# A change to a kernel

A Trainium2 kernel in Tile for eight cores. Each change is traced through the code before it is run; then its result is given, and at the end why.

## The reference

~~~python
import numpy as np
import jax
import jax.numpy as jnp
def _softmax(x, axis=-1):
    return jax.nn.softmax(x, axis=axis)
def _gelu(x):
    return jax.nn.gelu(x, approximate=True)
def _silu(x):
    return jax.nn.silu(x)
def _sigmoid(x):
    return jax.nn.sigmoid(x)
def _layernorm(x, axis=-1, eps=1e-05):
    m = jnp.mean(x, axis=axis, keepdims=True)
    v = jnp.var(x, axis=axis, keepdims=True)
    return (x - m) / jnp.sqrt(v + eps)
def _scatter_add(tgt, idx, src, axis=0):
    return tgt.at[idx].add(src)
def _segment_sum(src, seg, n):
    return jax.ops.segment_sum(src, seg, n)
kernel_name = 'mk_xattn_ffn_d1_seqx_r8_f5614c'
def setup_float32(seed: int=0):
    np.random.seed(seed)
    _w = jnp.asarray
    def _rec_inputs():
        import jax
        import jax.numpy as jnp
        _rk = jax.random.key(0)
        x = -0.0003929 + 0.9999 * jax.random.normal(jax.random.fold_in(_rk, 1), (4, 256, 256), jnp.float32)
        _lenS = 256 - jax.random.randint(jax.random.fold_in(_rk, 7), (4,), 0, max(1, 256 // 4) + 1, jnp.int32)
        _lenS2 = 256 - jax.random.randint(jax.random.fold_in(_rk, 8), (4,), 0, max(1, 256 // 4) + 1, jnp.int32)
        _ctx_2048P = jax.random.normal(jax.random.fold_in(_rk, 11), (4, 16, 256), jnp.float32)
        _ctx_2048c = jax.random.dirichlet(jax.random.fold_in(_rk, 511), 0.3 * jnp.ones((16,), jnp.float32), (4, 256))
        _ctx_2048t = jnp.einsum('bsk,bkd->bsd', _ctx_2048c, _ctx_2048P)
        _ctx_2048t = _ctx_2048t * jax.lax.rsqrt(jnp.mean(jnp.square(_ctx_2048t)) + 1e-12) * 0.953939
        ctx_2048 = -0.000514642 + 1.00011 * (_ctx_2048t + 0.3 * jax.random.normal(jax.random.fold_in(_rk, 611), (4, 256, 256), jnp.float32))
        return (x, ctx_2048)
    x, ctx_2048 = _rec_inputs()
    def _L0_xattn_setup():
        import jax, jax.numpy as jnp
        import numpy as np
        DIM = 256
        NHEADS = 32
        HEAD_DIM = DIM // NHEADS
        EPS = 1e-06
        def _rmsnorm(t):
            return t * jax.lax.rsqrt(jnp.mean(t * t, axis=-1, keepdims=True) + EPS)
        key = jax.random.key(0)
        kx, kc, kq, kk, kv = jax.random.split(key, 5)
        x = jax.random.normal(kx, (2, 512, DIM), dtype=jnp.float32)
        context = jax.random.normal(kc, (2, 64, DIM), dtype=jnp.float32)
        std = 0.02
        Wq = jax.random.normal(kq, (DIM, DIM), dtype=jnp.float32) * std
        Wk = jax.random.normal(kk, (DIM, DIM), dtype=jnp.float32) * std
        Wv = jax.random.normal(kv, (DIM, DIM), dtype=jnp.float32) * std
        return {'x': x, 'context': context, 'Wq': Wq, 'Wk': Wk, 'Wv': Wv}
    _L0_xattn_all = _L0_xattn_setup()
    _L0_xattn_in = {k: v for k, v in _L0_xattn_all.items() if k in ('Wq', 'Wk', 'Wv')}
    del _L0_xattn_all
    def _L0_ffn_setup():
        import jax, jax.numpy as jnp
        import numpy as np
        B, S, H = (2, 256, 256)
        I = 512
        E = 8
        TOP_K = 4
        key = jax.random.key(0)
        k0, k1, k2, k3, k4 = jax.random.split(key, 5)
        scale = 0.02
        return {'hidden_states': jax.random.normal(k0, (B, S, H), dtype=jnp.float32), 'router_w': jax.random.normal(k1, (H, E), dtype=jnp.float32) * scale, 'w1': jax.random.normal(k2, (E, H, I), dtype=jnp.float32) * scale, 'w2': jax.random.normal(k3, (E, I, I), dtype=jnp.float32) * scale, 'w3': jax.random.normal(k4, (E, I, H), dtype=jnp.float32) * scale}
    _L0_ffn_all = _L0_ffn_setup()
    _L0_ffn_in = {k: v for k, v in _L0_ffn_all.items() if k in ('router_w', 'w1', 'w2', 'w3')}
    del _L0_ffn_all
    return {'x': x, 'ctx_2048': ctx_2048, 'L0_xattn_Wq': _L0_xattn_in['Wq'], 'L0_xattn_Wk': _L0_xattn_in['Wk'], 'L0_xattn_Wv': _L0_xattn_in['Wv'], 'L0_ffn_router_w': _L0_ffn_in['router_w'], 'L0_ffn_w1': _L0_ffn_in['w1'], 'L0_ffn_w2': _L0_ffn_in['w2'], 'L0_ffn_w3': _L0_ffn_in['w3']}
def reference_float32(x, ctx_2048, L0_xattn_Wq, L0_xattn_Wk, L0_xattn_Wv, L0_ffn_router_w, L0_ffn_w1, L0_ffn_w2, L0_ffn_w3):
    import jax
    import jax.numpy as jnp
    def _L0_xattn_ref(x, context, Wq, Wk, Wv):
        import jax, jax.numpy as jnp
        import numpy as np
        DIM = 256
        NHEADS = 32
        HEAD_DIM = DIM // NHEADS
        EPS = 1e-06
        def _rmsnorm(t):
            return t * jax.lax.rsqrt(jnp.mean(t * t, axis=-1, keepdims=True) + EPS)
        b, n, _ = x.shape
        m = context.shape[1]
        q = x @ Wq.T
        k_raw = context @ Wk.T
        v_raw = context @ Wv.T
        q = q.reshape(b, n, NHEADS, HEAD_DIM).transpose(0, 2, 1, 3)
        kv = jnp.concatenate([k_raw, v_raw], axis=-1)
        kv = kv.reshape(b, m, NHEADS, HEAD_DIM, 2)
        k = kv[..., 0].transpose(0, 2, 1, 3)
        v = kv[..., 1].transpose(0, 2, 1, 3)
        q = _rmsnorm(q)
        k = _rmsnorm(k)
        scale = HEAD_DIM ** (-0.5)
        scores = jnp.einsum('bhnd,bhmd->bhnm', q, k) * scale
        attn = jax.nn.softmax(scores, axis=-1)
        out = jnp.einsum('bhnm,bhmd->bhnd', attn, v)
        return out.transpose(0, 2, 1, 3).reshape(b, n, NHEADS * HEAD_DIM)
    def _L0_ffn_ref(hidden_states, router_w, w1, w2, w3):
        import jax, jax.numpy as jnp
        import numpy as np
        B, S, H = (2, 256, 256)
        I = 512
        E = 8
        TOP_K = 4
        b, s, h = hidden_states.shape
        x = hidden_states.reshape(-1, h)
        T = x.shape[0]
        router_logits = x @ router_w
        router_probs = jax.nn.softmax(router_logits, axis=-1)
        top_k_probs, top_k_idx = jax.lax.top_k(router_probs, TOP_K)
        top_k_probs = top_k_probs / jnp.sum(top_k_probs, axis=-1, keepdims=True)
        gates = jnp.zeros((T, E), dtype=x.dtype)
        gates = gates.at[jnp.arange(T)[:, None], top_k_idx].add(top_k_probs)
        h1 = jax.nn.silu(jnp.einsum('th,ehi->eti', x, w1))
        h2 = jax.nn.silu(jnp.einsum('eti,eij->etj', h1, w2))
        out_e = jnp.einsum('etj,ejh->eth', h2, w3)
        out = jnp.einsum('eth,te->th', out_e, gates)
        return out.reshape(b, s, h)
    x = x + _L0_xattn_ref(_layernorm(x, axis=-1), ctx_2048, L0_xattn_Wq, L0_xattn_Wk, L0_xattn_Wv)
    x = x + _L0_ffn_ref(_layernorm(x, axis=-1), L0_ffn_router_w, L0_ffn_w1, L0_ffn_w2, L0_ffn_w3)
    return x
_drawn_inputs = setup_float32
def setup_float32(seed=0):
    import zlib
    import numpy as np
    out = dict(_drawn_inputs(seed))
    spreads = {}
    factors = {'L0_ffn_router_w': 8.0, 'L0_ffn_w1': 6.723, 'L0_ffn_w2': 6.649, 'L0_ffn_w3': 6.636}
    for name, (base, spread) in spreads.items():
        noise = np.random.default_rng([zlib.crc32(name.encode()), seed]).standard_normal(out[name].shape)
        drawn = base * np.exp(spread * noise) if base else spread * noise
        out[name] = jnp.asarray(drawn.astype(out[name].dtype))
    for name, factor in factors.items():
        out[name] = (out[name] * factor).astype(out[name].dtype)
    return out
def setup_inputs():
    return {k: jnp.asarray(v).astype(jnp.bfloat16) for k, v in setup_float32(0).items()}
def reference(**inputs):
    out = reference_float32(**{k: v.astype(jnp.float32) for k, v in inputs.items()})
    return jax.tree.map(lambda v: v.astype(jnp.bfloat16), out)
~~~

## The kernel

This version passes the check below.

~~~python
import concourse.bass as bass
import concourse.tile as tile
from concourse import libnrt, mybir
from contextlib import ExitStack
F32 = mybir.dt.float32
BF16 = mybir.dt.bfloat16
AF = mybir.ActivationFunctionType
ALU = mybir.AluOpType
AX = mybir.AxisListType
ET = mybir.EngineType
def input_shard_spec():
    return {
        "x": (("core_a", "core_b"), "hbm", None),
        "ctx_2048": (("core_a", "core_b"), None, None),
    }
def kernel(tc, ins, outs):
    nc = tc.nc
    out = outs[0]
    x_d, ctx_d = ins["x"], ins["ctx_2048"]
    wq_d, wk_d, wv_d = ins["L0_xattn_Wq"], ins["L0_xattn_Wk"], ins["L0_xattn_Wv"]
    rw_d = ins["L0_ffn_router_w"]
    w1_d, w2_d, w3_d = ins["L0_ffn_w1"], ins["L0_ffn_w2"], ins["L0_ffn_w3"]
    E = 8
    S = lambda i: slice(i * 128, (i + 1) * 128)
    with ExitStack() as st:
        cp = st.enter_context(tc.tile_pool(name="const", bufs=1))
        wp = st.enter_context(tc.tile_pool(name="work", bufs=2))
        psS = st.enter_context(tc.tile_pool(name="psS", bufs=2, space=bass.MemoryType.PSUM))
        psW = st.enter_context(tc.tile_pool(name="psW", bufs=3, space=bass.MemoryType.PSUM))
        psD = st.enter_context(tc.tile_pool(name="psD", bufs=1, space=bass.MemoryType.PSUM))
        st.enter_context(tc.manual_schedule(engines={ET.PE, ET.Activation, ET.DVE, ET.SP, ET.Pool}))
        x_s = cp.tile([128, 256], BF16, name="x_s")
        ctx_s = cp.tile([128, 2, 256], BF16, name="ctx_s")
        wk_s = cp.tile([128, 2, 256], BF16, name="wk_s")
        wq_s = cp.tile([128, 2, 256], BF16, name="wq_s")
        wvT = cp.tile([128, 2, 256], BF16, name="wvT")
        rw_s = cp.tile([128, 2, 8], BF16, name="rw_s")
        nc.sync.dma_start(out=x_s[:], in_=x_d[0, :, :])
        nc.sync.dma_start(out=ctx_s[:], in_=ctx_d[0, :, :].rearrange("(c p) d -> p c d", p=128))
        nc.sync.dma_start(out=wk_s[:], in_=wk_d[:, :].rearrange("(p s) d -> p s d", s=2))
        nc.sync.dma_start(out=wq_s[:], in_=wq_d[:, :].rearrange("(c p) d -> p c d", p=128))
        nc.sync.dma_start_transpose(out=wvT[:], in_=wv_d[:, :])
        nc.sync.dma_start(out=rw_s[:], in_=rw_d[:, :].rearrange("(c p) e -> p c e", p=128))
        w1_s = [cp.tile([128, 2, 512], BF16, name=f"w1_{e}") for e in range(E)]
        w2_s = [cp.tile([128, 4, 512], BF16, name=f"w2_{e}") for e in range(E)]
        w3_s = [cp.tile([128, 4, 256], BF16, name=f"w3_{e}") for e in range(E)]
        w_sb, w_dr = {1: w1_s, 2: w2_s, 3: w3_s}, {1: w1_d, 2: w2_d, 3: w3_d}
        for k, e in ([(1, e) for e in range(6)] + [(2, e) for e in range(4)] + [(2, 4), (1, 6), (1, 7), (2, 5), (3, 0), (2, 6), (3, 1), (2, 7)]
                     + [(3, e) for e in range(2, 8)]):
            nc.sync.dma_start(out=w_sb[k][e][:], in_=w_dr[k][e, :, :].rearrange("(c p) i -> p c i", p=128))
        nc.scalar.preload_act_table_set("natural_log_exp_and_others")
        warm = cp.tile([128, 512], BF16, name="warm")
        ones_b = cp.tile([128, 128], BF16, name="ones_b")
        eps6 = cp.tile([128, 1], F32, name="eps6")
        ident = cp.tile([128, 128], BF16, name="ident")
        b0 = cp.tile([128, 16, 8], BF16, name="b0")
        blk = cp.tile([128, 16, 8], BF16, name="blk")
        nc.vector.memset(ones_b[:], 1.0)
        nc.vector.memset(warm[:], 0.0)
        nc.vector.memset(eps6[:], 1e-6)
        eps_hi = 1.046875 * 2.0 ** -20
        epsr = cp.tile([64, 256], BF16, name="epsr")
        nc.gpsimd.memset(epsr[0:32, :], eps_hi / 32)
        nc.gpsimd.memset(epsr[32:64, :], (1e-6 - eps_hi) / 32)
        nc.gpsimd.memset(b0[:], 0.125)
        nc.gpsimd.affine_select(b0[:], b0[:], pattern=[[-8, 16], [0, 8]], compare_op=ALU.is_ge, fill=0.0, base=0, channel_multiplier=1)
        nc.gpsimd.affine_select(blk[:], b0[:], pattern=[[8, 16], [0, 8]], compare_op=ALU.is_ge, fill=0.0, base=7, channel_multiplier=-1)
        nc.gpsimd.affine_select(ident[:], ones_b[:], pattern=[[-1, 128]], compare_op=ALU.is_equal, fill=0.0, base=0, channel_multiplier=1)
        mask = cp.tile([128, 8, 64], BF16, name="mask")
        blk8 = cp.tile([128, 8, 1], BF16, name="blk8")
        nc.vector.tensor_tensor(blk8[:], blk[:, 0:8, 0:1], blk[:, 8:16, 0:1], op=ALU.add)
        nc.vector.tensor_scalar(mask[:], blk8[:].to_broadcast([128, 8, 64]), 8.0, None, op0=ALU.mult)
        ebase = cp.tile([128, 8], F32, name="ebase")
        every = cp.tile([128, 7, 256], BF16, name="every")
        mhalf = cp.tile([128, 1], F32, name="mhalf")
        vaug = cp.tile([128, 2, 34, 9], BF16, name="vaug")
        def keep_warm(n, cols=128, where=(psD, "d")):
            wps = where[0].tile([128, 512], F32, tag=where[1], name="wps")
            for _ in range(n):
                nc.tensor.matmul(wps[:, 0:cols], lhsT=warm[:, 0:128], rhs=warm[:, 0:cols], start=True, stop=True)
        def tposes(dst, blocks, eng, ps=None):
            n = len(blocks[0])
            if ps is None:
                ps = psW.tile([128, 2, n * 128], BF16, tag="w", name="ps_t")
            for ic in range(2):
                for oc in range(n):
                    nc.tensor.transpose(ps[:, ic, S(oc)], blocks[ic][oc], ident[:])
            if eng == "v":
                nc.vector.tensor_copy(dst, ps[:])
            else:
                nc.scalar.copy(dst, ps[:])
        wqT = cp.tile([128, 2, 256], BF16, name="wqT")
        xcT = cp.tile([128, 2, 128], BF16, name="xcT")
        stt = wp.tile([128, 6], F32, name="st_a")
        mv = wp.tile([128, 2], F32, name="mv_a")
        xc = wp.tile([128, 256], BF16, name="xc")
        ev = wp.tile([128, 1], F32, name="ev")
        evd = cp.tile([128, 128], BF16, name="evd")
        ctxT = cp.tile([128, 2, 256], BF16, name="ctxT")
        wkTe = cp.tile([128, 2, 128], BF16, name="wkTe")
        wkTo = cp.tile([128, 2, 128], BF16, name="wkTo")
        nc.gpsimd.memset(vaug[:, :, 0:32, 8:9], 1.0)
        nc.gpsimd.memset(vaug[:, :, 32:34, :], 0.0)
        nc.gpsimd.memset(ebase[:], 2.718281828459045)
        nc.gpsimd.memset(mhalf[:], -0.5)
        p_s = [cp.tile([128, 17, 64], BF16, name=f"p_s{k}") for k in range(3)]
        for k in range(3):
            nc.gpsimd.memset(p_s[k][:, 16, :], 0.0)
        both = cp.tile([128, 128], BF16, name="both")
        attb = [cp.tile([128, 8, 2, 8], BF16, name=f"attb{k}") for k in range(2)]
        for k in range(2):
            nc.gpsimd.memset(attb[k][:], 0.0)
        nc.gpsimd.memset(every[:], 0.0)
        keep_warm(19)
        nc.vector.bn_stats(stt[:], x_s[:])
        nc.vector.bn_aggr(mv[:], stt[:])
        nc.vector.tensor_scalar(xc[:], x_s[:], mv[:, 0:1], None, op0=ALU.subtract)
        tposes(ctxT[:], [[ctx_s[:, oc, S(ic)] for oc in range(2)] for ic in range(2)], "v")
        tposes(wkTe[:], [[wk_s[:, 0, S(ic)]] for ic in range(2)], "a")
        tposes(xcT[:], [[xc[:, S(ic)]] for ic in range(2)], "v")
        tposes(wqT[:, :, S(0)], [[wq_s[:, 0, S(ic)]] for ic in range(2)], "a", psD.tile([128, 2, 128], BF16, tag="d", name="wq_ps"))
        nc.vector.tensor_scalar(ev[:], mv[:, 1:2], 1e-5, 1e-6, op0=ALU.add, op1=ALU.mult)
        nc.vector.tensor_scalar(evd[:], ident[:], ev[:, 0:1], None, op0=ALU.mult)
        kT_ps = [psS.tile([128, 256], F32, tag="s", name="kT_ps")[:], None]
        tposes(wqT[:, :, S(1)], [[wq_s[:, 1, S(ic)]] for ic in range(2)], "v", psS.tile([128, 2, 128], BF16, tag="s", name="wq_ps"))
        blk2 = blk[:].rearrange("p a b -> p (a b)")
        qT_ps = [None, None]
        kT = cp.tile([128, 2, 256], BF16, name="kT")
        qn = [None, None]
        qT_ps[0] = psS.tile([128, 128], F32, tag="s", name="qT_ps")[:]
        def rows(t, ic, s):
            return t[:, ic, :].rearrange("p (o s) -> p s o", s=2)[:, s, :]
        def qproj(oc):
            if oc == 1:
                qT_ps[1] = psW.tile([128, 128], F32, tag="w", name="qT_ps")[:]
            for ic in range(2):
                nc.tensor.matmul(qT_ps[oc], lhsT=wqT[:, ic, S(oc)], rhs=xcT[:, ic, :], start=ic == 0, stop=ic == 1)
        def kproj(oc):
            if oc == 1:
                kT_ps[1] = psD.tile([128, 256], F32, tag="d", name="kT_ps")[:]
            for ic in range(2):
                nc.tensor.matmul(kT_ps[oc], lhsT=(wkTe[:, ic, :], rows(wvT, ic, 0))[oc], rhs=ctxT[:, ic, :], start=ic == 0, stop=ic == 1)
        def square(ps, n):
            sq = wp.tile([128, n], BF16, name="sq", bufs=4)
            nc.scalar.activation(sq[:], ps, AF.Square)
            return sq
        def meansq(sq, n, q, ps=None):
            ms = psW.tile([128, n], F32, tag="w", name="ms") if ps is None else ps
            nc.tensor.matmul(ms[:], lhsT=blk2, rhs=sq[:], start=True, stop=not q)
            if q:
                nc.tensor.matmul(ms[:], lhsT=ones_b[:], rhs=evd[:], start=False, stop=True)
            return ms
        def lnx(ms, n, q):
            ln = wp.tile([128, n], F32, name="ln", bufs=4)
            if q:
                nc.scalar.activation(ln[:], ms[:], AF.Ln)
            else:
                nc.scalar.activation(ln[:], ms[:], AF.Ln, bias=eps6[:, 0:1])
            return ln
        def expx(ln, n):
            rs = wp.tile([128, n], F32, name="rr", bufs=4)
            nc.scalar.activation(rs[:], ln[:], AF.Exp, scale=-0.5)
            return rs
        def qnorm(oc, rq):
            qn[oc] = cp.tile([128, 1, 128], BF16, name=f"qn{oc}")
            nc.vector.scalar_tensor_tensor(qn[oc][:, 0, :], qT_ps[oc], 8.0 ** -0.5, rq, op0=ALU.mult, op1=ALU.mult)
        qbd = [None] * 8
        def blockdiag(i, eng=nc.vector):
            half, u = divmod(i, 4)
            oc, g = divmod(u, 2)
            qbd[i] = wp.tile([128, 4, 64], BF16, name="qbd", bufs=8)
            eng.tensor_tensor(qbd[i][:], qn[oc][:, :, 64 * half:64 * half + 64].to_broadcast([128, 4, 64]), mask[:, 4 * g:4 * g + 4, :], op=ALU.mult)
        kproj(0)
        sq_k0 = square(kT_ps[0], 256)
        qproj(0)
        sq_q0 = square(qT_ps[0], 128)
        qm = cp.tile([128, 4, 64], F32, name="qm")
        nc.vector.tensor_tensor(qm[:], qT_ps[0][:, 0:64].unsqueeze(1).to_broadcast([128, 4, 64]), mask[:, 0:4, :], op=ALU.mult)
        qproj(1)
        sq_q1 = square(qT_ps[1], 128)
        ms_k0 = meansq(sq_k0, 256, False)
        ln_k0 = lnx(ms_k0, 256, False)
        ms_q0 = meansq(sq_q0, 128, True)
        ln_q0 = lnx(ms_q0, 128, True)
        kproj(1)
        ms_1 = psW.tile([128, 384], F32, tag="w", name="ms")
        nc.tensor.matmul(ms_1[:, 0:128], lhsT=blk2, rhs=sq_q1[:], start=True, stop=False)
        nc.tensor.matmul(ms_1[:, 0:128], lhsT=ones_b[:], rhs=evd[:], start=False, stop=True)
        nc.tensor.matmul(ms_1[:, 128:384], lhsT=ones_b[0:64, :], rhs=epsr[:], start=True, stop=False)
        keep_warm(5, 128, (psW, "w"))
        sq_k1 = square(kT_ps[1], 256)
        rq0 = expx(ln_q0, 128)
        rk0 = expx(ln_k0, 256)
        qbd[0] = wp.tile([128, 4, 64], BF16, name="qbd", bufs=8)
        nc.vector.scalar_tensor_tensor(qbd[0][:], qm[:], 8.0 ** -0.5, rq0[:, 0:64].unsqueeze(1).to_broadcast([128, 4, 64]), op0=ALU.mult, op1=ALU.mult)
        nc.vector.tensor_tensor(kT[:, 0, :], kT_ps[0], rk0[:], op=ALU.mult)
        qnorm(0, rq0[:])
        nc.gpsimd.tensor_tensor(both[:, 0:64], ident[:, 0:64], ident[:, 64:128], op=ALU.add)
        nc.gpsimd.tensor_copy(both[:, 64:128], both[:, 0:64])
        nc.tensor.matmul(ms_1[:, 128:384], lhsT=blk2, rhs=sq_k1[:], start=False, stop=True)
        tposes(wkTo[:], [[wk_s[:, 1, S(ic)]] for ic in range(2)], "v")
        r_1 = expx(lnx(ms_1, 384, True), 384)
        blockdiag(1)
        qnorm(1, r_1[:, 0:128])
        for i in range(4, 8):
            blockdiag(i, nc.gpsimd)
        s_ps = [None] * 8
        o_ps = {}
        P = (slice(0, 64), slice(64, 128))
        def score(i):
            oc = i % 4 // 2
            s_ps[i] = psS.tile([128, 2, 2, 4, 64], F32, tag="s", name="s_ps")
            for kc in range(2):
                for ab in range(2):
                    nc.tensor.matmul(s_ps[i][:, ab, kc, :, :], lhsT=kT[P[ab], oc, S(kc)], rhs=qbd[i][P[ab], :, :], start=True, stop=True)
        def probs(i):
            nc.scalar.activation(p_s[i % 3][:, 0:16, :].rearrange("p a t -> p (a t)"), s_ps[i][:].rearrange("p a k j t -> p (a k j t)"), AF.Exp)
        def pv(i, n=3):
            half, u = divmod(i, 4)
            oc, g = divmod(u, 2)
            if half == 1:
                if g == 0:
                    o_ps[half, oc] = psW.tile([128, 8, 2, 9], F32, tag="w", name="o_ps")
                for ab in range(2):
                    for j in range(0, 4, 2):
                        h = 8 * ab + 4 * g + j
                        for kc in range(2):
                            b = 8 * ab + 4 * kc + j
                            w = p_s[i % 3][:, b:b + 2, :]
                            nc.tensor.matmul(o_ps[half, oc][:, h // 2, :, :], lhsT=w.rearrange("p a t -> p (a t)"), rhs=vaug[:, kc, 16 * oc + h:16 * oc + h + 2, :], start=kc == 0, stop=kc == 1)
                return
            o_ps[i] = psW.tile([128, 2, 4, 27], F32, tag="w", name="o_ps")
            for ab in range(2):
                for j in range(4):
                    h = 8 * ab + 4 * g + j
                    for kc in range(2):
                        b = 8 * ab + 4 * kc + j
                        w = p_s[i % 3][:, b:b + 2, :]
                        nc.tensor.matmul(o_ps[i][:, ab, j, 0:9 * n], lhsT=w.rearrange("p a t -> p (a t)"), rhs=vaug[:, kc, 16 * oc + h:16 * oc + h + n, :], start=kc == 0, stop=kc == 1)
        acc = cp.tile([128, 256], F32, name="acc")
        st_b = cp.tile([128, 4, 6], F32, name="st_b")
        mv_b = cp.tile([128, 2], F32, name="mv_b")
        rs_b = cp.tile([128, 1], F32, name="rs_b")
        ve_b = cp.tile([128, 1], F32, name="ve_b")
        yn = cp.tile([128, 256], BF16, name="yn")
        ynf = cp.tile([128, 256], F32, name="ynf")
        yc = cp.tile([128, 256], BF16, name="yc")
        ylo = cp.tile([128, 256], BF16, name="ylo")
        ynT = cp.tile([128, 2, 128], BF16, name="ynT")
        yloT = cp.tile([128, 2, 128], BF16, name="yloT")
        def heads_b(pt):
            o = o_ps[1, pt]
            rden = [wp.tile([128, 8], F32, name="rden_b", bufs=4) for _ in P]
            for s, p in enumerate(P):
                nc.vector.reciprocal(rden[s][p, :], o[p, :, s, 8])
            for s, p in enumerate(P):
                nc.vector.tensor_tensor(attb[pt][p, :, s, :], o[p, :, s, 0:8], rden[s][p, :].unsqueeze(2).to_broadcast([64, 8, 8]), op=ALU.mult)
        def join_b(pt, pool):
            ps = pool[0].tile([128, 128], F32, tag=pool[1], name="ps_b")
            nc.tensor.matmul(ps[:], lhsT=both[:], rhs=attb[pt][:].rearrange("p h s d -> p (h s d)"), start=True, stop=True)
            return ps
        def finish_b(ps):
            p = P[1]
            for pt in range(2):
                nc.vector.tensor_tensor(acc[p, S(pt)], ps[pt][p, :], x_s[p, S(pt)], op=ALU.add)
            for pt in range(2):
                nc.vector.bn_stats(st_b[p, pt, :], acc[p, S(pt)])
                if pt == 0:
                    nc.vector.tensor_scalar(st_b[p, 0, 2:3], st_b[p, 0, 2:3], 256 * 1e-5, None, op0=ALU.add)
        def finish_unit(i):
            p = P[0]
            o = o_ps[i]
            rden = wp.tile([128, 2, 4], F32, name="rden_u")
            att = wp.tile([128, 2, 4, 8], F32, name="att_u")
            nc.vector.reciprocal(rden[p], o[p, :, :, 8])
            yield
            nc.vector.tensor_tensor(att[p], o[p, :, :, 0:8], rden[p].unsqueeze(3).to_broadcast([64, 2, 4, 8]), op=ALU.mult)
            yield
            ac, xs = (t[p, S(i // 2)].rearrange("p (a g f) -> p a g f", a=2, g=2)[:, :, i % 2, :] for t in (acc, x_s))
            nc.vector.tensor_tensor(ac, att[p].rearrange("p a j d -> p a (j d)"), xs, op=ALU.add)
            yield
            nc.vector.bn_stats(st_b[p, i, :], ac)
            if i == 0:
                nc.vector.tensor_scalar(st_b[p, 0, 2:3], st_b[p, 0, 2:3], 256 * 1e-5, None, op0=ALU.add)
            yield
        def stats(half):
            p = P[half]
            nc.vector.bn_aggr(mv_b[p, :], st_b[p, 0:4 - 2 * half, :].rearrange("p a b -> p (a b)"))
            nc.gpsimd.tensor_tensor(rs_b[p, :], mv_b[p, 1:2], mhalf[p, :], op=ALU.pow)
            nc.vector.tensor_scalar(yc[p, :], acc[p, :], mv_b[p, 0:1], None, op0=ALU.subtract)
        def normalize(half):
            p = P[half]
            nc.vector.tensor_scalar(yn[p, :], yc[p, :], rs_b[p, 0:1], None, op0=ALU.mult)
        def transpose_half(half):
            p = P[half]
            ps = psD.tile([128, 2, 64], BF16, tag="d", name="ps_y")
            for ic in range(2):
                nc.tensor.transpose(ps[:, ic, :], yn[p, S(ic)], ident[p, p])
            nc.vector.tensor_copy(ynT[:, :, p], ps[:])
        mine = cp.tile([128, 256], BF16, name="mine")
        gate = cp.tile([128, 8], F32, name="gate")
        h1 = [None] * E
        h2 = [None] * E
        for e in range(E):
            h1[e] = wp.tile([128, 4, 128], BF16, name="h1", bufs=E)
            h2[e] = wp.tile([128, 4, 128], BF16, name="h2", bufs=E)
        def h1_mm(e, ps, p):
            for c in range(4):
                for ic in range(2):
                    nc.tensor.matmul(ps[:, c, :], lhsT=w1_s[e][:, ic, S(c)], rhs=ynT[:, ic, p], start=ic == 0, stop=ic == 1)
        def H1set(e, n, half, where=(psS, "s"), mid=None):
            ps = where[0].tile([128, n, 4, 64], F32, tag=where[1], name="h1_ps")
            pv_ = [ps[:, k, :, :] for k in range(n)]
            for k in range(n):
                h1_mm(e + k, pv_[k], P[half])
                if mid and k == 0:
                    mid()
            for k in range(n):
                nc.scalar.activation(h1[e + k][:, :, P[half]], pv_[k], AF.Silu)
        def H1(e):
            ps = psS.tile([128, 4, 128], F32, tag="s", name="h1_ps")
            h1_mm(e, ps, slice(0, 128))
            nc.scalar.activation(h1[e][:], ps[:], AF.Silu)
        def H2(e, half=None):
            p = slice(0, 128) if half is None else P[half]
            n = 128 if half is None else 64
            ps = psW.tile([128, 4, n], F32, tag="w", name="h2_ps")
            for c in range(4):
                for ic in range(4):
                    nc.tensor.matmul(ps[:, c, :], lhsT=w2_s[e][:, ic, S(c)], rhs=h1[e][:, ic, p], start=ic == 0, stop=ic == 3)
            nc.scalar.activation(h2[e][:, :, p], ps[:], AF.Silu)
        def Y(e, halves=False):
            dst = mine if e == E - 1 else acc
            if not halves:
                ps = psW.tile([128, 256], F32, tag="w", name="y_ps")
                for ic in range(4):
                    nc.tensor.matmul(ps[:], lhsT=h2[e][:, ic, :], rhs=w3_s[e][:, ic, :], start=ic == 0, stop=ic == 3)
            for c in range(2):
                if halves:
                    pool, tag = ((psW, "w"), (psS, "s"))[c]
                    half = pool.tile([128, 128], F32, tag=tag, name="y_ps")
                    for ic in range(4):
                        nc.tensor.matmul(half[:], lhsT=h2[e][:, ic, :], rhs=w3_s[e][:, ic, S(c)], start=ic == 0, stop=ic == 3)
                src = half[:] if halves else ps[:, S(c)]
                nc.vector.scalar_tensor_tensor(dst[:, S(c)], src, gate[:, e:e + 1], acc[:, S(c)], op0=ALU.mult, op1=ALU.add)
        lg = cp.tile([128, 8], F32, name="lg")
        def router_lo():
            nc.gpsimd.tensor_scalar(ynf[:], acc[:], mv_b[:, 0:1], rs_b[:, 0:1], op0=ALU.subtract, op1=ALU.mult)
            nc.gpsimd.tensor_tensor(ylo[:], ynf[:], yn[:], op=ALU.subtract)
        def router_tposes():
            tposes(yloT[:], [[ylo[:, S(ic)]] for ic in range(2)], "v", psD.tile([128, 2, 128], BF16, tag="d", name="ps_l"))
        def router(pool=True):
            lg_ps = psD.tile([128, 8], F32, tag="d", name="lg_ps")
            n = 0
            for t in (ynT, yloT):
                for ic in range(2):
                    nc.tensor.matmul(lg_ps[:], lhsT=t[:, ic, :], rhs=rw_s[:, ic, :], start=n == 0, stop=n == 3)
                    n += 1
            top = wp.tile([128, 8], F32, name="top")
            sel = wp.tile([128, 8], F32, name="sel")
            ex = wp.tile([128, 8], F32, name="ex")
            dsum = wp.tile([128, 1], F32, name="dsum")
            nc.vector.tensor_copy(lg[:], lg_ps[:])
            nc.vector.max(top[:], lg[:])
            nc.vector.tensor_scalar(sel[:], lg[:], top[:, 3:4], None, op0=ALU.is_ge)
            nc.vector.tensor_scalar(lg[:], lg[:], top[:, 0:1], None, op0=ALU.subtract)
            if pool:
                nc.gpsimd.tensor_tensor(ex[:], ebase[:], lg[:], op=ALU.pow)
            else:
                nc.scalar.activation(ex[:], lg[:], AF.Exp)
            nc.vector.tensor_tensor(ex[:], ex[:], sel[:], op=ALU.mult)
            nc.vector.reduce_sum(dsum[:], ex[:], axis=AX.X)
            nc.vector.reciprocal(dsum[:], dsum[:])
            nc.vector.tensor_scalar(gate[:], ex[:], dsum[:, 0:1], None, op0=ALU.mult)
        bound = cp.tile([128, 4], F32, name="bound")
        safe = cp.tile([128, 1], BF16, name="safe")
        flag = cp.tile([1, 1], mybir.dt.int32, name="flag")
        guarded = (ET.PE, ET.Activation, ET.DVE)
        regs = nc.alloc_registers("unsafe", engines=guarded)
        SAFE = 7.5
        def guard_bounds():
            for oc in range(2):
                nc.vector.tensor_reduce(bound[:, oc:oc + 1], qn[oc][:, 0, :], axis=AX.X, op=ALU.max, apply_absolute_value=True)
            nc.vector.tensor_reduce(bound[:, 2:4], kT[:], axis=AX.X, op=ALU.max, apply_absolute_value=True)
            nc.vector.tensor_tensor(bound[:, 0:2], bound[:, 0:2], bound[:, 2:4], op=ALU.mult)
            nc.vector.tensor_scalar(safe[:], bound[:, 0:1], bound[:, 1:2], SAFE, op0=ALU.add, op1=ALU.is_le)
        def guard_flag():
            n_ps = psD.tile([128, 1], F32, tag="d", name="n_ps")
            nc.tensor.matmul(n_ps[:], lhsT=ones_b[:], rhs=safe[:], start=True, stop=True)
            nc.vector.tensor_scalar(flag[:], n_ps[0:1, :], 127.5, None, op0=ALU.is_lt)
        def true_max_path():
            keep_warm(20)
            attf = cp.tile([128, 32, 8], F32, name="attf")
            for g in range(8):
                oc, j = divmod(4 * g, 16)
                fq = wp.tile([128, 4, 128], BF16, name="fq")
                nc.vector.scalar_tensor_tensor(fq[:], qn[oc][:].to_broadcast([128, 4, 128]), 8.0, blk[:, j:j + 4, 0:1].to_broadcast([128, 4, 128]), op0=ALU.mult, op1=ALU.mult)
                f_ps = psS.tile([128, 4, 256], F32, tag="s", name="f_ps")
                for h in range(4):
                    nc.tensor.matmul(f_ps[:, h, :], lhsT=fq[:, h, :], rhs=kT[:, oc, :], start=True, stop=True)
                nmax = wp.tile([128, 4], F32, name="nmax")
                nc.vector.tensor_reduce(nmax[:], f_ps[:], axis=AX.X, op=ALU.max, negate=True)
                pf = wp.tile([128, 4, 256], BF16, name="pf")
                for h in range(4):
                    nc.scalar.activation(pf[:, h, :], f_ps[:, h, :], AF.Exp, bias=nmax[:, h:h + 1])
                t_ps = psW.tile([128, 4, 2, 128], BF16, tag="w", name="t_ps")
                for h in range(4):
                    for kc in range(2):
                        nc.tensor.transpose(t_ps[:, h, kc, :], pf[:, h, S(kc)], ident[:])
                pfT = wp.tile([128, 4, 2, 128], BF16, name="pfT")
                nc.vector.tensor_copy(pfT[:], t_ps[:])
                of = psW.tile([128, 4, 9], F32, tag="w", name="of")
                for h in range(4):
                    for kc in range(2):
                        nc.tensor.matmul(of[:, h, :], lhsT=pfT[:, h, kc, :], rhs=vaug[:, kc, 4 * g + h, :], start=kc == 0, stop=kc == 1)
                fden = wp.tile([128, 4], F32, name="fden")
                nc.vector.reciprocal(fden[:], of[:, :, 8])
                nc.vector.tensor_tensor(attf[:, 4 * g:4 * g + 4, :], of[:, :, 0:8], fden[:].unsqueeze(2).to_broadcast([128, 4, 8]), op=ALU.mult)
            nc.vector.tensor_tensor(acc[:], attf[:].rearrange("p h d -> p (h d)"), x_s[:], op=ALU.add)
            nc.vector.bn_stats(st_b[:, 0, :], acc[:])
            nc.vector.bn_aggr(mv_b[:], st_b[:, 0, :])
            nc.vector.tensor_scalar(ve_b[:], mv_b[:, 1:2], 1e-5, None, op0=ALU.add)
            nc.scalar.activation(ve_b[:], ve_b[:], AF.Ln)
            nc.scalar.activation(rs_b[:], ve_b[:], AF.Exp, scale=-0.5)
            nc.vector.tensor_scalar(ynf[:], acc[:], mv_b[:, 0:1], rs_b[:, 0:1], op0=ALU.subtract, op1=ALU.mult)
            nc.vector.tensor_copy(yn[:], ynf[:])
            nc.vector.tensor_tensor(ylo[:], ynf[:], yn[:], op=ALU.subtract)
            for half in range(2):
                transpose_half(half)
            router_tposes()
            router(False)
            for e in range(E):
                H1(e)
            for e in range(E):
                H2(e)
            for e in range(E):
                Y(e)
        score(0)
        probs(0)
        score(1)
        probs(1)
        nc.vector.tensor_tensor(kT[:, 1, :], kT_ps[1], r_1[:, 128:384], op=ALU.mult)
        blockdiag(2)
        v_ps = psW.tile([128, 2, 256], F32, tag="w", name="v_ps")
        for kc in range(2):
            for s in range(2):
                vo = v_ps[:, kc, :].rearrange("p (s o) -> p s o", s=2)[:, s, :]
                for ic in range(2):
                    nc.tensor.matmul(vo, lhsT=ctxT[:, ic, S(kc)], rhs=(wkTo[:, ic, :], rows(wvT, ic, 1))[s], start=ic == 0, stop=ic == 1)
        keep_warm(5, 128)
        nc.vector.tensor_copy(vaug[:, :, 0:32, 0:8], v_ps[:].rearrange("p k (h d) -> p k h d", d=8))
        blockdiag(3)
        for i in range(6):
            if i == 3:
                pv(i, n=1)
            if i + 2 < 8:
                score(i + 2)
                probs(i + 2)
            if i != 3:
                pv(i)
            if i == 0 or i == 1:
                for _ in finish_unit(i):
                    pass
            if i == 4:
                keep_warm(8)
            if i == 3:
                for _ in zip(finish_unit(2), finish_unit(3)):
                    pass
                stats(0)
        normalize(0)
        transpose_half(0)
        heads_b(0)
        pv(6)
        H1set(0, 2, 0, (psW, "w"), mid=lambda: pv(7))
        heads_b(1)
        ps_b = [join_b(0, (psD, "d"))]
        H1set(2, 2, 0)
        ps_b.append(join_b(1, (psW, "w")))
        finish_b(ps_b)
        H1set(4, 2, 0)
        stats(1)
        normalize(1)
        router_lo()
        H2(0, 0)
        H2(1, 0)
        H2(2, 0)
        H2(3, 0)
        transpose_half(1)
        H2(4, 0)
        guard_bounds()
        H1set(0, 4, 1)
        H1set(4, 2, 1)
        H2(0, 1)
        H2(1, 1)
        router_tposes()
        H2(2, 1)
        router()
        H2(3, 1)
        H1(6)
        guard_flag()
        nc.reg_load(regs[ET.DVE], flag[:])
        H2(4, 1)
        H1(7)
        H2(5)
        Y(0)
        H2(6)
        Y(1)
        Y(2)
        Y(3)
        Y(4)
        H2(7)
        for e in range(5, E):
            Y(e, True)
        nc.reg_load(regs[ET.PE], flag[:])
        nc.reg_load(regs[ET.Activation], flag[:])
        unsafe = nc.snap(regs, engines=guarded, donate=True)
        with tc.If(unsafe > 0):
            true_max_path()
        rows_out = out[:, :, :].rearrange("b s d -> (b s) d").rearrange("(r p) f -> p r f", p=128)
        nc.sync.dma_start(out=rows_out[:, 0, :], in_=mine[:])
        with tc.collective(replica_groups=[list(range(8))], shared_outs=[every[:]], sems=1) as cc:
            (recv,) = cc.sems
            for arm in tc.SwitchCoreId([ET.Pool]):
                rank, node = arm.logical % 8, arm.node_id_4
                phys = [libnrt.logical_to_physical_core_id(arm.logical - rank + r, node) % 128 for r in range(8)]
                masks = [libnrt.get_dma_mask_from_physical(phys[r], phys[0]) for r in range(8)]
                if rank:
                    to = libnrt.PhysicalAddress.from_phys(phys[0], node_id=node)
                    cc.remote_dma(every[:, rank - 1, :], mine[:], remote_sem=recv, pid=to.pnc, routing_id=to.rid, dma_engine_mask=masks[rank])
                else:
                    cc.wait_entry_barrier(synchronizes=[])
                    cc.wait_inc(recv, sum(m.bit_count() for m in masks[1:]), acquire=[every[:]])
        nc.sync.dma_start(out=rows_out[:, 1:8, :], in_=every[:])
~~~

## The check

Each version is built for the chip and then run in the instruction-level simulator with its race detector on. The run must end, and the outputs must be finite and agree with the reference within bounds. A version can fail by a data race, a semaphore race, a deadlock, NaN or inf, wrong values, a read of memory that it has not written, or a refusal by the build. The simulator fills memory that was never written with NaN and refuses most reads of bytes that still belong to an earlier tile. Tile gives a tile its slot at its first write; tiles of one tag take their slots in the order in which the code first writes them, while other ready work may be reordered; a deadlock over slots is found when the kernel is built. The race detector takes semaphore waits and drains, with what follows from them, as order. Queue order serves between TensorE's matmuls and transposes, except in the row-tile case below; on another engine it does not order a compute instruction's write after an earlier compute instruction's read, whatever the distance. It also counts as data races, when nothing orders them, two engines on one PSUM bank and 32-partition quadrant, reads included; two matmuls from different row tiles of one tiling mode into one bank and quadrant; and two Pool instructions in which different Q7 cores both read or both write the same 16 partitions, the cores being counted from each operand's start partition. A wait on an engine's compute instruction covers its earlier compute instructions. Most reads of SBUF or PSUM bytes last written under another tensor's name are refused, padding included.

## Change 1, to the kernel above

~~~diff
--- before.py
+++ after.py
@@ -447,26 +447,34 @@
                 vo = v_ps[:, kc, :].rearrange("p (s o) -> p s o", s=2)[:, s, :]
                 for ic in range(2):
                     nc.tensor.matmul(vo, lhsT=ctxT[:, ic, S(kc)], rhs=(wkTo[:, ic, :], rows(wvT, ic, 1))[s], start=ic == 0, stop=ic == 1)
-        keep_warm(5, 128)
+        keep_warm(1, 128)
         nc.vector.tensor_copy(vaug[:, :, 0:32, 0:8], v_ps[:].rearrange("p k (h d) -> p k h d", d=8))
         blockdiag(3)
-        for i in range(6):
-            if i == 3:
-                pv(i, n=1)
-            if i + 2 < 8:
-                score(i + 2)
-                probs(i + 2)
-            if i != 3:
-                pv(i)
-            if i == 0 or i == 1:
-                for _ in finish_unit(i):
-                    pass
-            if i == 4:
-                keep_warm(8)
-            if i == 3:
-                for _ in zip(finish_unit(2), finish_unit(3)):
-                    pass
-                stats(0)
+        def finish_units(*units):
+            for _ in zip(*(finish_unit(i) for i in units)):
+                pass
+        def next_unit(i):
+            score(i)
+            probs(i)
+        next_unit(2)
+        keep_warm(4, 128)
+        next_unit(3)
+        pv(0)
+        finish_units(0)
+        pv(1)
+        finish_units(1)
+        next_unit(4)
+        pv(2)
+        pv(3, n=1)
+        next_unit(5)
+        finish_units(2)
+        finish_units(3)
+        stats(0)
+        next_unit(6)
+        pv(4)
+        keep_warm(8)
+        next_unit(7)
+        pv(5)
         normalize(0)
         transpose_half(0)
         heads_b(0)
~~~

### Trace

1. The hunk, in order.
 - `keep_warm(5, 128)` becomes `keep_warm(1, 128)` after the `v_ps` matmuls (pool psD, tag "d").
 - The `for i in range(6)` loop goes.
 - `finish_units(*units)` is new and drives `finish_unit` (tags "rden_u", "att_u"; tiles `acc`, `st_b`).
 - `next_unit(i)` is new and is `score(i)` plus `probs(i)` (psS tag "s"; `p_s[i % 3]`).
 - A written-out sequence of units follows, with `keep_warm(4, 128)` between units 2 and 3 and `keep_warm(8)` after `pv(4)`.
 - `finish_units(2)` and `finish_units(3)` run one after the other, where the loop interleaved them.

2. The warm matmuls: 5 become 1 + 4. Each call takes a `wps` tile in psD, which has one buffer. Before them, tag "d" held `kT_ps[1]`, whose last reader, `nc.vector.tensor_tensor(kT[:, 1, :], kT_ps[1], ...)`, stands earlier in the code. Between the first and second `wps` tile only PE instructions write tag "d", and nobody reads `wps`. After them the next "d" tile is the `wps` of `keep_warm(8)`, then `ps_y`. The slot passes along in code order. `warm` is memset early. This place closes.

3. The unit orders, written out.
 - Old: s2, pv0, f0, s3, pv1, f1, s4, pv2, pv3, s5, f2 with f3, stats, s6, pv4, warm, s7, pv5.
 - New: s2, warm, s3, pv0, f0, pv1, f1, s4, pv2, pv3, s5, f2, f3, stats, s6, pv4, warm, s7, pv5.
 - Here sN is score plus probs. Two differences concern data: s3 now precedes pv0, and f2 and f3 are serial.

4. Score slots: does s3 before pv0 run out of psS? `s_ps[i]` is 2·2·4·64 = 1024 fp32, 4 KiB, two banks; two buffers make 4 banks. Tiles 0 and 1 are held at first, unit 2 takes the slot of unit 0 after `probs(0)` has read it, and unit 3 takes the slot of unit 1 after `probs(1)`. The ACT reads precede those writes in code. No `pv` is needed to free a score slot, so there is no cycle. `qbd[3]` is written by `blockdiag(3)` before the sequence, and `kT[:, 1, :]` is complete before it. Closed.

5. Value slots: psW has three buffers of tag "w". `v_ps` holds one until `tensor_copy(vaug...)`. `o_ps[0]`, `o_ps[1]` and `o_ps[2]` are first written in that order, and `o_ps[3]` needs the slot freed by `finish_unit(0)` (or an earlier free one), whose instructions stand before `pv(3)` in code. `o_ps[4]` and `o_ps[5]` are half 0? `divmod(4, 4)` gives half 1, so `pv(4)` makes `o_ps[1, 0]`, and `pv(5)` has g = 1 and reuses it. `pv(4)` follows f0 and f1, so a slot is free. No deadlock.

6. The probability buffers: `p_s` is three tiles, chosen by `p_s[i % 3]`, and they are fixed const tiles, not rotated by a pool. Which unit's contents does each `pv` read? `probs(i)` writes `p_s[i % 3][:, 0:16, :]`.
 - probs(0) writes p_s[0]; probs(1) writes p_s[1]; probs(2) writes p_s[2].
 - probs(3), 3 % 3 = 0, writes p_s[0], all 16 blocks.
 - pv(0), 0 % 3 = 0, then reads `w = p_s[i % 3][:, b:b + 2, :]` from p_s[0].
 In the old order pv0 stood before s3, so `probs(3)` waited for pv0's reads. In the new one `next_unit(3)` stands before `pv(0)`. Program order is what the dependency tracking follows: `probs(3)` is ordered after `probs(0)` (write after write), and pv0 is ordered after `probs(3)` (read after write). So pv0 certainly sees the exponentials of unit 3.

7. The remaining trips.
 - pv1 reads p_s[1]; s4, which rewrites it, comes after. Good.
 - pv2 reads p_s[2]; s5 comes after. Good.
 - pv3 reads p_s[0], still unit 3, before s6. Good.
 - pv4 reads p_s[1] from s4, before s7. Good.
 - pv5 reads p_s[2] from s5; pv6 p_s[0] from s6; pv7 p_s[1] from s7. Good.
 Unit 0 alone is hit.

8. Is the misread harmful, or do the two units hold alike values? Unit 0 is half 0, oc 0, g 0; unit 3 is half 0, oc 1, g 1. The scores of unit 3 come from `kT[.., 1, ..]` and `qbd[3]` with `qn[1]`, hence other heads (20–23 and 28–31) of the same 64 tokens. pv0 multiplies them with `vaug[:, kc, h:...]` for heads 0–3 and 8–11. Numerator and denominator both come from the same wrong weights, since column 8 of `vaug` is 1.0, so the result is a properly normalised average under the wrong heads' attention: finite and plausible. No later line rewrites that part of `acc`; `finish_unit(0)` stores it with `x_s`.

9. Size. q and k are rms-normed over 8 dimensions, so a score has a spread of the order of 1 and weights differ by factors between heads. The values are 256 terms of weights of std 0.02, about 0.3 each, and the context has shared structure over 16 prototypes, so swapped attention moves the outputs by several hundredths to a tenth on 64 of 256 columns for half the tokens. The error also enters the layer norm, the router's top 4 (`is_ge` against `top[:, 3:4]`), and the experts, whose weights are scaled up by more than 6. A flipped expert choice changes whole rows. That is well above bf16 rounding of the passing code.

10. Could it fail earlier in another way? p_s[0] block 16 stays 0.0 from its memset, so the `b:b + 2` read reaching 16 is initialised. The guard measures `qn` and `kT`, not `p_s`, so the slow path does not take over and recompute. Serial f2 and f3 use two-buffer `rden_u` and `att_u`, and write disjoint columns of `acc` and entries of `st_b`; `stats(0)` follows all four. Accesses between ACT and PE on p_s are ordered by Tile's tracking, so no race arises, nor a semaphore fault.

11. Weighing: slots, banks and initialisation hold. The one fault is certain on every schedule: `probs(3)` overwrites p_s[0] before `pv(0)` reads it, giving finite, wrong attention for eight heads on the first 64 tokens of each core. The forecast is wrong values; the only doubt is how loose the bounds are.

Verdict before the run: it gives wrong values (chance of passing: 4 in 100).

### Result

The version gave wrong values.

~~~text
AssertionError: relative error 4.669892e-02 > 2e-2
assert 0.04669891813935397 < 0.02
~~~

## Trying a fix

Steps 6 and 8 found it: `next_unit(3)` rewrites `p_s[0]` before `pv(0)` reads it, so unit 0 takes the weights of unit 3. The reported relative error, 0.0467 against 0.02, fits that finite, normalised but wrong attention. The repair must put `pv(0)` before `next_unit(3)`.

~~~diff
--- before.py
+++ after.py
@@ -459,6 +459,6 @@
         next_unit(2)
         keep_warm(4, 128)
+        pv(0)
         next_unit(3)
-        pv(0)
         finish_units(0)
         pv(1)
~~~

`pv(0)` then reads unit 0 and `probs(3)` waits for it; every later `p_s` reuse already follows its reader. The split warm matmuls, the late `finish_units(0)` and the serial finishes stay. `o_ps[0]` and `o_ps[1]` fit psW's three slots, and `finish_units(0)` still precedes `pv(1)`. Score slots are released by `probs`, not by `pv`. The remaining risk is a fault hidden by the wrong values, and none is visible. Chance of passing: 95 in 100.

The patched version passed the check.

The run confirms that putting `pv(0)` ahead of `next_unit(3)` cures the fault; the patched version was not run on a chip. It gives up one part of the change, unit 3's score and `probs(3)` ahead of `pv(0)`. "The repair must put `pv(0)` before `next_unit(3)`" is too strong: a fourth `p_s` tile, its block 16 zeroed like that of the others, with `i % 4` in `probs` and in both branches of `pv`, would also keep unit 0's weights.

## Why change 1 failed

A read takes the last value written before it in program order, and Tile enforces exactly that order. The three `p_s` tiles come from a `bufs=1` pool under fixed names, so nothing rotates them. Before the change only the place of `pv(0)` in the loop, ahead of `probs(3)`, protected unit 0's weights in `p_s[0]`.

A chip would compute the same wrong attention, since the program itself orders the overwrite before the read (not run).

The trace in hindsight. The forecast was right, by the true cause. One clause of step 8 is false: later lines do write that part of `acc` again, since `Y` stores to `acc` for every expert but the last. `Y` adds to what `acc` holds, so the wrong attention stays in it and the conclusion stands. Step 6 decided it, and step 7, recounted, leaves unit 0 as the only one hit. The slots of steps 4 and 5, the heads of step 8 and the 64 columns of step 9 recount correctly. Step 9 estimated the size of the error without a run; the result settles the doubt that step 11 left about the bounds. The patched version keeps the split warm matmuls, `next_unit(3)` ahead of `finish_units(0)`, and the serial `finish_units(2)` and `finish_units(3)`, which shows that together these are harmless in the check.

To carry over. When a change moves producers earlier over buffers picked by an index modulo n, list the units written but not yet read at each point. If two of them share a residue, the later write replaces data still needed, and the tracked dependencies will faithfully enforce that wrong order.
